# A change to a kernel

A Trainium2 kernel in raw Bass. Each change is traced through the code before it is run; then its result is given, and at the end why.

## The inputs

From the reference program:

~~~python
kernel_name = 'mk_early_fusion_d1_tok_img768_r4_66c0dc'
~~~

The reference program's inputs, by name, type and shape:

~~~text
x: float32 [16, 3, 128, 128]
txt: float32 [16, 32, 192]
L0_tok_conv_w: float32 [192, 3, 16, 16]
L0_tok_conv_b: float32 [192]
L0_tok_wq: float32 [192, 192]
L0_tok_bq: float32 [192]
L0_tok_wk: float32 [192, 192]
L0_tok_bk: float32 [192]
L0_tok_wv: float32 [192, 192]
L0_tok_bv: float32 [192]
L0_tok_wo: float32 [192, 192]
L0_tok_bo: float32 [192]
L0_attn_W_in: float32 [192, 768]
L0_attn_conv_w: float32 [4, 1, 384]
L0_attn_conv_b: float32 [384]
L0_attn_W_x: float32 [384, 80]
L0_attn_W_dt: float32 [48, 384]
L0_attn_b_dt: float32 [384]
L0_attn_A_log: float32 [384, 16]
L0_attn_D_param: float32 [384]
L0_attn_W_out: float32 [384, 192]
L0_ffn_w_in: float32 [1024, 192]
L0_ffn_g_in: float32 [192]
L0_ffn_w_out: float32 [192, 512]
L0_ffn_g_out: float32 [512]
~~~

## The kernel

This version passes the check below. Parts that the changes do not touch are left out, as marked.

~~~python
from contextlib import ExitStack
import math
import concourse.bass as bass
from concourse import mybir
F32 = mybir.dt.float32
BF16 = mybir.dt.bfloat16
ALU = mybir.AluOpType
ACT = mybir.ActivationFunctionType
AX = mybir.AxisListType
NB, NP, NT = 16, 64, 32
L = NP + NT
D = 192
F = 96
HEADS, HD = 12, 16
HPT = F // HD
KT = 6
PAIRS = NB // 2
GP = 512
DI, CT = 384, 3
NS = 16
RANK = 48
HB = NB // 2
HT = HB * L
FH = 512
KW = 4
MAGIC = 12582912.0
SMALL_T = 2.0 ** -8
LN_EPS, RMS_EPS, Q_EPS = 1e-5, 1e-6, 1e-5
HALF_LN_GUARD = 0.5 * 12.0 * math.log(10.0)
A_LOG_TOP = 80.0
QB = 4
QT = QB * L
NQ = NB // QB
PAIR = 2
BLOCK = NS // PAIR
QSTEPS = 3 * BLOCK
STEPS = NQ * QSTEPS
VRING, GRING = 6, 4
A_LOG_LOW = -80.0
EDGE_DECAY = 256.0
SCORES0_AT = 2
STEP = CT * QT
PW = PAIR * QT
VECTOR_C = (1, 4, 6)
MIXER = dict(stats=-34, root=-33, xn=-32, turn=-31, turned=-30, xi0=-30, xi1=-29, xi2=-29, tap0=-29, tap1=-28, tap2=-28,
             conv0=-28, conv1=-27, conv2=-26, z0=-15, z1=-14, z2=-13, tz0=-14, tz1=-13, tz2=-12, zs0=-13, zs1=-12, zs2=-11,
             tu=-25, us=-22, x=-22, x_out=-21, dt0=-21, dt1=-20, dt2=-19, dto0=-20, dto1=-19, dto2=-18, exps=-17, logs=-16,
             series_a=-15, series_b=-13, select=-14, larger=-11, total=-9, times_u=-8, later=-6, edges=-4)
FFN = dict(yg0=-15, yg1=-7, yg2=1, out0=2, out1=3, add0=3, add1=4, spread=5, root_in=6, center=6, gain_in=7, max_in=9,
           scale_in=10, quant_in=11, q1=12, q1_out=13, mean_square=23, scale_out=25, quant_out0=26, quant_out1=27,
           q2a=27, q2b=28, q2_out0=28, q2_out1=29, f2a=29, f2b=30, finish0=30, finish1=31)
for b in range(QB):
    FFN.update({"gate%d" % b: 13 + b, "tanh%d" % b: 14 + b, "silu%d" % b: 15 + b, "up%d" % b: 16 + b, "times%d" % b: 17 + b,
                "square%d" % b: 18 + b, "gain%d" % b: 19 + b, "max%d" % b: 21 + b})
AT = {(name, q): QSTEPS * q + r for q in range(1, NQ) for name, r in MIXER.items()}
AT.update({(name, q): QSTEPS * (q + 1) + r for q in range(NQ) for name, r in FFN.items()})
FIRST_MIXER = dict(stats=-6, root=-6, xn=-5, turn=-5, turned=-4, xi0=-3, xi1=-2, xi2=-2, tap0=0, tap1=0, tap2=1,
                   conv0=1, conv1=1, conv2=2, z0=12, z1=13, z2=14, tz0=13, tz1=14, tz2=15, zs0=14, zs1=15, zs2=16,
                   tu=3, us=5, x=5, x_out=6, dt0=6, dt1=7, dt2=8, dto0=7, dto1=8, dto2=9, exps=10, logs=11,
                   series_a=12, series_b=14, select=13, larger=15, total=18, times_u=19, later=21, edges=22)
AT.update({(name, 1): g for name, g in FIRST_MIXER.items()})
AT.update({("plus1", 0): 2, ("later1", 0): 2, ("times_u1", 0): 3, ("edges1", 0): 4,
           ("plus2", 0): 5, ("later2", 0): 7, ("times_u2", 0): 8, ("edges2", 0): 9})
FIRST_STEP, LAST_STEP = -6, STEPS + 32
def due(name, g):
    return [q for q in range(NQ) if AT.get((name, q)) == g]
SCALAR_WORK = dict(xn=4, turned=2, tap0=1, tap1=1, tap2=1, tz0=1, tz1=1, tz2=1, tu=2, x_out=1, dto0=2, dto1=2, dto2=2,
                   exps=2, logs=6, quant_in=4, q1_out=2, tanh0=1, tanh1=1, tanh2=1, tanh3=1, square0=1, square1=1,
                   square2=1, square3=1, quant_out0=2, quant_out1=2, q2_out0=2, q2_out1=2)
def scalar_work(g):
    return sum(n for name, n in SCALAR_WORK.items() for q in due(name, g))
PE_JOBS = (("turn", (("turn", 0), ("turn", 1))), ("xi0", (("xi", 0),)), ("xi1", (("xi", 1),)), ("xi2", (("xi", 2),)),
           ("z0", (("z", 0),)), ("z1", (("z", 1),)), ("z2", (("z", 2),)), ("x", (("x", 0),)),
           ("dt0", (("dt", 0),)), ("dt1", (("dt", 1),)), ("dt2", (("dt", 2),)), ("out0", (("out", 0),)), ("out1", (("out", 1),)),
           ("q1", (("q1", 0), ("q1", 1))),
           ("gate0", (("gate", 0),)), ("gate1", (("gate", 1),)), ("gate2", (("gate", 2),)), ("gate3", (("gate", 3),)),
           ("up0", (("up", 0),)), ("up1", (("up", 1),)), ("up2", (("up", 2),)), ("up3", (("up", 3),)),
           ("q2a", (("q2", 0), ("q2", 1))), ("q2b", (("q2", 2), ("q2", 3))), ("f2a", (("f2", 0),)), ("f2b", (("f2", 1),)))
LAST_READ = {"turn0": "turned", "turn1": "turned", "x0": "x_out", "q10": "q1_out", "q11": "q1_out",
             "q20": "q2_out0", "q21": "q2_out0", "q22": "q2_out1", "q23": "q2_out1", "f20": "finish0", "f21": "finish1"}
for i in range(QB):
    LAST_READ.update({"xi%d" % i: "conv%d" % i, "z%d" % i: "zs%d" % i, "dt%d" % i: "dto%d" % i, "out%d" % i: "add%d" % i,
                      "gate%d" % i: "silu%d" % i, "up%d" % i: "times%d" % i})
JOBS = [("turn", 0, 0), ("turn", 0, 1), ("xi", 0, 0), ("xi", 0, 1), ("xi", 0, 2), ("z", 0, 0), ("z", 0, 1), ("z", 0, 2),
        ("x", 0, 0), ("dt", 0, 0), ("dt", 0, 1), ("dt", 0, 2)]
FRONT_JOBS = len(JOBS)
for g in range(FIRST_STEP, LAST_STEP):
    for stage, jobs in PE_JOBS:
        for q in due(stage, g):
            JOBS += [(kind, q, i) for kind, i in jobs]
WIDE_FROM = JOBS.index(("out", NQ - 1, 0))
ORDINAL = {key: sum(k[0] == key[0] for k in JOBS[:i + 1]) for i, key in enumerate(JOBS)}
def banks_of_jobs():
    last, of, before = {}, {}, {}
    for i, key in enumerate(JOBS):
        open_ = range(6, 8) if i < FRONT_JOBS else range(5, 8) if i < WIDE_FROM else range(8)
        left = AT.get((LAST_READ["%s%d" % (key[0], key[2])], key[1]), FIRST_STEP - FRONT_JOBS + i)
        of[key] = min(open_, key=lambda k: last.get(k, (FIRST_STEP - 99, k)))
        before[key] = last[of[key]][2] if of[key] in last else None
        last[of[key]] = (left, i, key)
    return of, before
BANK_OF, BEFORE = banks_of_jobs()
def early_fusion(nc, x_cols, txt, cw, vec96, wq, wk, wv, wo, bo, vec128, w_in, w_xd, w_xbc, w_dt, w_out,
                 f_in, f_out, g_in, g_out, cst, out):
    bc_dram = nc.dram_tensor("bc_rows", (NQ, NS, 2, QT), F32).ap()
    with ExitStack() as ctx:
        def sb(name, shape, dt=F32):
            return ctx.enter_context(nc.sbuf_tensor(name, shape, dt))
        sems = {}
        def sem(name):
            if name not in sems:
                sems[name] = ctx.enter_context(nc.semaphore(name))
            return sems[name]
        CST = sb("cst_sb", [128, 262])
        ident, headmask = CST[:, 0:128], CST[0:F, 256:262]
        v128 = sb("v128", [128, 69])
        convw = v128[:, 0:12].rearrange("p (m k) -> p m k", k=KW)
        convb, bdt, dpar = v128[:, 12:15], v128[:, 15:18], v128[:, 18:21]
        alog = v128[:, 21:69]
        Aneg = sb("Aneg", [128, NS, CT])
        Ahalf = sb("Ahalf", [128, NS, CT])
        edge = sb("edge", [128, CT])
        guard = sb("guard", [128, 1])
        magic = sb("magic", [128, 2])
        minus_half = sb("minus_half", [128, QB])
        minus_one = sb("minus_one", [128, QB])
        eighth = sb("eighth", [128, 128])
        diagD = sb("diagD", [128, CT, 128])
        v96 = sb("v96", [F, 8])
        w_in_sb = sb("w_in_sb", [F, 2, 2 * DI])
        w_x_sb = sb("w_x_sb", [128, CT, F])
        w_dt_sb = sb("w_dt_sb", [RANK, DI])
        w_out_sb = sb("w_out_sb", [128, CT, D])
        f_in_q = sb("f_in_q", [F, 2, 2 * FH], BF16)
        f_out_q = sb("f_out_q", [128, 4, D], BF16)
        g_in_bc = sb("g_in_bc", [F, D])
        g_out_bc = sb("g_out_bc", [F, FH])
        bo_bc = sb("bo_bc", [NP, D])
        ones = sb("ones", [128, 128])
        wsum = sb("wsum", [128, 2])
        wmean = sb("wmean", [128, 2])
        wscale = sb("wscale", [128, 2])
        bst = sb("bst", [L, QB, 6])
        bmv = sb("bmv", [L, QB, 2])
        rstd = sb("rstd", [L, QB])
        nmr = sb("nmr", [L, QB])
        h = sb("h", [L, NB, D])
        bc = sb("bc", [128, BLOCK, PAIR, 2, QT])
        keep = sb("keep", [128, QT])
        SLOTS, RINGS = 0, 10 * STEP
        MIX = RINGS + (VRING + GRING) * PW
        REST = MIX + STEP + 2 * QB * D + QT
        BIG = REST + 7024
        big = sb("big", [128, BIG])
        used = [0]
        def carve(n, lanes=128, at=None):
            if at is not None:
                used[0] = at
            a = used[0]
            used[0] += n
            assert used[0] <= BIG, used[0]
            return big[0:lanes, a:a + n]
        def tile3(n=CT, at=None):
            return carve(n * QT, at=at).rearrange("p (m t) -> p m t", m=n)
        used[0] = SLOTS
        u, delta, later, du, sres = ([None, None] for _ in range(5))
# ... lines 167 to 170 left out
        pres = tile3(at=MIX)
        xn = carve(QB * D, L).rearrange("p (b c) -> p b c", b=QB)
# ... lines 173 to 202 left out
        y2T = carve(QB * 4 * L // 2).bitcast(BF16).rearrange("p (s g t) -> p s g t", s=QB, g=4)
        def part(slots, q, m=slice(0, CT)):
            return slots[q % 2][:, m]
        PS = ctx.enter_context(nc.psum_tensor("PS", [128, 8 * 512], F32))
        def bank(i, n=1):
            return PS[:, 512 * i:512 * (i + n)]
        y_sum = bank(0)[:, 0:QT]
        def states(g):
            return bank(1 + 2 * (g % 2), 2)[:, 0:PW]
        def state_of(g, e):
            return states(g)[:, QT * e:QT * (e + 1)]
        def place(g):
            return g // QSTEPS, g // BLOCK % CT, g % BLOCK
        def on_vector(g):
            return g % BLOCK in VECTOR_C
        def count(vector, g):
            return sum(on_vector(k) == vector for k in range(g + 1))
        def rows_of(g, s):
            return bc[:, g % BLOCK, :, s, :]
        def pair(ap):
            return ap.rearrange("p (e t) -> p e t", e=PAIR)
        values_out, turned_out = bank(4)[:, 0:HEADS * (HD + 1)], bank(4)[0:F, 256:512]
        project_out = bank(5)[0:NP, 0:2 * D]
        def job_bank(*key):
            return bank(BANK_OF[key])
        def job_here(engine, kind, q, i):
            engine.wait_ge(sem("job_" + kind), ORDINAL[kind, q, i])
        def job_left(engine, kind, q, i):
            engine.wait_ge(sem("left_" + kind), ORDINAL[kind, q, i])
        def released(engine, g):
            if on_vector(g):
                engine.wait_ge(sem("c_vector"), count(True, g))
            else:
                engine.wait_ge(sem("guarded"), count(False, g))
        def summed_ready(engine, g):
            if on_vector(g):
                engine.wait_ge(sem("c_vector"), count(True, g))
            else:
                engine.wait_ge(sem("c_pool"), count(False, g))
        def delta_of(q, m):
            return m + 1 if q == 0 else CT + q
        LOADS = {"x1": 1, "cw": 1, "v": 3, "qkv": 3, "wo": 2, "txt": 1, "ffn": 2, "mix": 5, "g": 2}
# ... lines 245 to 247 left out
            def load(name, dst, src):
                sp.dma_start(dst, src).then_inc(sem("ld_" + name), 16)
# ... lines 250 to 271 left out
            def store(q):
                sp.wait_ge(sem("left_f2"), ORDINAL["f2", q, 1])
                sp.dma_start(out[QB * q:QB * (q + 1)].rearrange("b l d -> l b d"),
                             h[:, QB * q:QB * (q + 1), :]).then_inc(sem("out_stored"), 16)
# ... lines 276 to 294 left out
        def _(pool):
            P = nc.gpsimd
            chain = [0]
            def link(ins):
                chain[0] += 1
                ins.then_inc(sem("pool_chain"), 1)
                pool.wait_ge(sem("pool_chain"), chain[0])
# ... lines 302 to 308 left out
            def block_keys(p):
                hf, c = p // 4, (p % 4) * 128
                pool.wait_ge(sem("qkv_sb"), 8 if hf == 0 else 12)
                if p >= 2:
                    pool.wait_ge(sem("s_ps"), p - 1)
                P.tensor_tensor(
                    kbd[:, p % 2],
                    kT[:, hf, :, c:c + 128].unsqueeze(2).broadcast_to([F, 2, HPT, 128]),
                    headmask.unsqueeze(1).unsqueeze(3).broadcast_to([F, 2, HPT, 128]),
                    ALU.mult).then_inc(sem("kbd_ready"), 1)
            def root(q):
                pool.wait_ge(sem("var_b"), q + 1)
                link(P.tensor_scalar(rstd[:, :], bmv[:, :, 1], 1.0, LN_EPS, ALU.mult, ALU.add))
                link(P.tensor_tensor(rstd[:, :], rstd[:, :], minus_half[0:L, :], ALU.pow))
                link(P.tensor_tensor(nmr[:, :], bmv[:, :, 0], rstd[:, :], ALU.mult))
                P.tensor_scalar(nmr[:, :], nmr[:, :], -1.0, 0.0, ALU.mult, ALU.add).then_inc(sem("norm_b"), 1)
            def series_a(q, m=slice(0, CT)):
                P.tensor_scalar(part(du, q, m), part(later, q, m), -0.5, 1.0, ALU.mult, ALU.add).then_inc(sem("half_series"), 1)
            def series_b(q, m=slice(0, CT)):
                P.tensor_tensor(part(du, q, m), part(du, q, m), part(later, q, m), ALU.mult).then_inc(sem("series_ready"), 1)
            def times_u(q, m=slice(0, CT)):
                pool.wait_ge(sem("delta_ready"), delta_of(q, m if q == 0 else 0))
                P.tensor_tensor(part(du, q, m), part(delta, q, m), part(u, q, m), ALU.mult).then_inc(sem("du_ready"), 1)
            def edges(q, m):
                pool.wait_ge(sem("later_ready"), CT * q + m + 1)
                pool.wait_ge(sem("du_ready"), delta_of(q, m))
                pool.wait_ge(sem("edge_ready"), 1)
                P.tensor_tensor(part(delta, q, m).rearrange("p (b l) -> p b l", b=QB)[:, :, 0], ones[:, 0:QB],
                                edge[:, m:m + 1].broadcast_to([128, QB]), ALU.mult).then_inc(sem("edges_in"), 1)
            def times_b(g):
                q, m, j = place(g)
                if m == 0:
                    pool.wait_ge(sem("bc_here%d" % j), 16 * (q + 1))
                if j == 0:
                    pool.wait_ge(sem("du_ready"), delta_of(q, m))
                if g >= VRING:
                    pool.wait_ge(sem("y_acc"), g - VRING + 1)
                P.tensor_tensor(pair(vR[:, g % VRING]), part(du, q, m).unsqueeze(1).broadcast_to([128, PAIR, QT]),
                                rows_of(g, 0), ALU.mult).then_inc(sem("v_ready"), 1)
            def times_c(g):
                pool.wait_ge(sem("guarded"), count(False, g))
                v = pair(vR[:, g % VRING])
                P.tensor_tensor(v, v, rows_of(g, 1), ALU.mult).then_inc(sem("c_pool"), 1)
            def root_in(q):
                S = st[:, q]
                pool.wait_ge(sem("var_ready"), q + 1)
                link(P.tensor_scalar(S[:, 2], dmv[:, q, :, 1], 1.0 + RMS_EPS, RMS_EPS * LN_EPS, ALU.mult, ALU.add))
                link(P.tensor_tensor(S[:, 2], S[:, 2], minus_half[0:L, :], ALU.pow))
            def center(q):
                if q:
                    job_here(pool, "q1", q - 1, 1)
                P.tensor_tensor(xq, h[:, QB * q:QB * (q + 1), :], dmv[:, q, :, 0:1].broadcast_to([L, QB, D]),
                                ALU.subtract).then_inc(sem("centered"), 1)
            def gain_in(q):
                pool.wait_ge(sem("ld_g"), 16 * LOADS["g"])
                pool.wait_ge(sem("centered"), q + 1)
                P.tensor_tensor(xq, xq, g_in_bc[:, :].unsqueeze(1).broadcast_to([L, QB, D]), ALU.mult
                                ).then_inc(sem("xg_ready"), 1)
            def scale_in(q):
                S = st[:, q]
                pool.wait_ge(sem("max_in"), q + 1)
                link(P.tensor_tensor(S[:, 4], S[:, 3], S[:, 2], ALU.mult))
                link(P.tensor_scalar(S[:, 4], S[:, 4], Q_EPS, 1.0, ALU.max, ALU.mult))
                link(P.tensor_tensor(S[:, 5], S[:, 4], minus_one[0:L, :], ALU.pow))
                link(P.tensor_tensor(S[:, 6], S[:, 5], S[:, 2], ALU.mult))
                P.tensor_scalar(S[:, 6], S[:, 6], 127.0, 0.0, ALU.mult, ALU.add).then_inc(sem("q1_scale"), 1)
                link(P.tensor_scalar(S[:, 8], S[:, 4], wmean[0:L, 0:1], 1.0 / 127.0, ALU.mult, ALU.mult))
                P.tensor_scalar(S[:, 18], S[:, 8], 0.5, 0.0, ALU.mult, ALU.add).then_inc(sem("half_scale"), 1)
                link(P.tensor_tensor(S[:, 17], S[:, 8], S[:, 8], ALU.mult))
                link(P.tensor_scalar(S[:, 17], S[:, 17], 0.5, 0.0, ALU.mult, ALU.add))
            def gain_out(q, b):
                pool.wait_ge(sem("sq_done"), QB * q + b + 1)
                P.tensor_tensor(yf[:, b], yf[:, b], g_out_bc[:, :], ALU.mult).then_inc(sem("yg_ready"), 1)
            def mean_square(q):
                S = st[:, q]
                pool.wait_ge(sem("sq_done"), QB * q + QB)
                link(P.tensor_tensor(S[:, 12], S[:, 17], S[:, 17], ALU.mult))
                link(P.tensor_tensor(S[:, 11], S[:, 12], S[:, 9], ALU.mult))
                link(P.tensor_scalar(S[:, 11], S[:, 11], 1.0 / FH, RMS_EPS, ALU.mult, ALU.add))
                link(P.tensor_tensor(S[:, 11], S[:, 11], minus_half[0:L, :], ALU.pow))
                link(P.tensor_tensor(S[:, 12], S[:, 11], S[:, 17], ALU.mult))
            def scale_out(q):
                S = st[:, q]
# ... lines 392 to 399 left out
            def beside(g):
                for q in due("root", g):
                    root(q)
                for q in due("series_a", g):
                    pool.wait_ge(sem("tt_ready"), delta_of(q, 0))
                    series_a(q)
                for q in due("series_b", g):
                    pool.wait_ge(sem("half_series"), delta_of(q, 0))
                    series_b(q)
                for q in due("times_u", g):
# ... lines 410 to 456 left out
        def _(pe):
            def mm(o_, l_, r_, start, stop):
                return pe.matmul(o_, l_, r_, start=start, stop=stop)
            pe.wait_ge(sem("ld_cw"), 16 * LOADS["cw"])
# ... lines 461 to 470 left out
            pe.wait_ge(sem("wsum_ready"), 1)
            mm(bank(7)[:, 0:2], ones[:, :], wsum[:, :], True, True).then_inc(sem("wsum_ps"), 1)
            pe.wait_ge(sem("ld_qkv"), 16 * LOADS["qkv"])
            at = 4
# ... lines 475 to 511 left out
            def turn_prob(p):
                pe.wait_ge(sem("p_ready"), p + 1)
                if p:
                    pe.wait_ge(sem("pT_sb"), p)
                for g in range(6):
                    ins = pe.transpose(bank(2, 2)[:, 128 * g:128 * g + 128], prob[:, p % 2, 128 * g:128 * g + 128],
                                       ident)
                ins.then_inc(sem("pT_ps"), 1)
# ... lines 520 to 532 left out
            def turn_out(p):
                pe.wait_ge(sem("ao_ready"), p + 1)
                if p:
                    pe.wait_ge(sem("aoT_sb"), p)
                for m in range(2):
                    ins = pe.transpose(turned_out[:, 128 * m:128 * m + 128], ao[:, p % 2, F * m:F * (m + 1)], ident)
                ins.then_inc(sem("aoT_ps"), 1)
# ... lines 540 to 550 left out
            issued = [0]
            def begin(*key):
                assert JOBS[issued[0]] == key, (JOBS[issued[0]], key)
                issued[0] += 1
                before = BEFORE[key]
                if before:
                    job_left(pe, *before)
                elif JOBS.index(key) >= WIDE_FROM:
                    pe.wait_ge(sem("yg_done"), CT * NQ)
                elif BANK_OF[key] == 5:
                    pe.wait_ge(sem("h_sb"), PAIRS)
                return job_bank(*key)
            def done(ins, kind):
                ins.then_inc(sem("job_" + kind), 1)
            def turn(q):
                pe.wait_ge(sem("xn_ready"), q + 1)
                for m in range(2):
                    o_ = begin("turn", q, m)
                    for b in range(QB):
                        ins = pe.transpose(o_[0:F, L * b:L * b + L], xn[:, b, F * m:F * (m + 1)], ident[0:L, 0:L])
                    done(ins, "turn")
            def in_proj(kind, q, j):
                if q == 0 and kind == "xi" and j == 0:
                    pe.wait_ge(sem("ld_mix"), 16 * LOADS["mix"])
                job_left(pe, "turn", q, 1)
                o_ = begin(kind, q, j)
                c = 128 * j + (DI if kind == "z" else 0)
                for m in range(2):
                    ins = mm(o_[:, 0:QT], w_in_sb[:, m, c:c + 128], xnT[:, m, :], m == 0, m == 1)
                done(ins, kind)
            def x_proj(q):
                pe.wait_ge(sem("u_ready"), q + 1)
                o_ = begin("x", q, 0)
                for m in range(CT):
                    ins = mm(o_[0:F, 0:QT], w_x_sb[:, m, :], part(u, q, m), m == 0, m == CT - 1)
                done(ins, "x")
            def dt_proj(q, m):
                job_left(pe, "x", q, 0)
                o_ = begin("dt", q, m)
                done(mm(o_[:, 0:QT], w_dt_sb[:, 128 * m:128 * m + 128], xd, True, True), "dt")
            def out_proj(q, j):
                pe.wait_ge(sem("yg_done"), CT * (q + 1))
                o_ = begin("out", q, j)
                for b2 in range(2):
                    t = L * (2 * j + b2)
                    for m in range(CT):
                        ins = mm(o_[0:L, D * b2:D * b2 + D], part(sres, q, m)[:, t:t + L], w_out_sb[:, m, :],
                                 m == 0, m == CT - 1)
                done(ins, "out")
            def turn_q1(q, j):
                pe.wait_ge(sem("q1_ready"), 2 * q + j + 1)
                o_ = begin("q1", q, j)[0:F, 0:4 * L].rearrange("p (b m t) -> p b m t", b=2, m=2)
                for b in range(2):
                    for m in range(2):
                        ins = pe.transpose(o_[:, b, m, :], xq[:, 2 * j + b, F * m:F * (m + 1)], ident[0:L, 0:L])
                done(ins, "q1")
            def ffn_in(kind, q, b):
                job_left(pe, "q1", q, b // 2)
                o_ = begin(kind, q, b)
                c = FH if kind == "gate" else 0
                for m in range(2):
                    ins = mm(o_[0:L, :], qTb[:, b, m, :], f_in_q[:, m, c:c + FH], m == 0, m == 1)
                done(ins, kind)
            def turn_q2(q, b):
                pe.wait_ge(sem("q2_ready"), QB * q + b + 1)
                o_ = begin("q2", q, b)
                for g in range(4):
                    ins = pe.transpose(o_[:, L * g:L * (g + 1)], yq[:, b, 128 * g:128 * g + 128], ident[0:L, 0:L])
                done(ins, "q2")
            def ffn_out(q, j):
                job_left(pe, "q2", q, 2 * j + 1)
                o_ = begin("f2", q, j)
                for b2 in range(2):
                    for g in range(4):
                        ins = mm(o_[0:L, D * b2:D * b2 + D], y2T[:, 2 * j + b2, g, :], f_out_q[:, g, :],
                                 g == 0, g == 3)
                done(ins, "f2")
            def sum_y(g):
                q, m, j = place(g)
                if j == 0:
                    if g:
                        pe.wait_ge(sem("yg_done"), g // BLOCK)
                    pe.matmul(y_sum, diagD[:, m, :], part(u, q, m), start=True, stop=False, skip_group_check=True)
                summed_ready(pe, g)
                for e in range(PAIR):
                    ins = pe.matmul(y_sum, eighth[:, :], vR[:, g % VRING, QT * e:QT * (e + 1)], start=False, stop=True,
                                    skip_group_check=True)
                ins.then_inc(sem("y_acc"), 1)
            def beside(g):
                for q in due("turn", g):
                    turn(q)
                for kind in ("xi", "z"):
                    for j in range(CT):
                        for q in due("%s%d" % (kind, j), g):
                            in_proj(kind, q, j)
                for q in due("x", g):
                    x_proj(q)
                for m in range(CT):
                    for q in due("dt%d" % m, g):
                        dt_proj(q, m)
                for j in range(2):
                    for q in due("out%d" % j, g):
                        out_proj(q, j)
                for q in due("q1", g):
                    turn_q1(q, 0)
                    turn_q1(q, 1)
                for kind in ("gate", "up"):
                    for b in range(QB):
                        for q in due("%s%d" % (kind, b), g):
                            ffn_in(kind, q, b)
                for q in due("q2a", g):
                    turn_q2(q, 0)
                    turn_q2(q, 1)
# ... lines 664 to 709 left out
        def _(act):
            A = nc.scalar
# ... lines 712 to 716 left out
            at = 0
            def evac(dst, bias):
                nonlocal at
                act.wait_ge(sem("qkv_ps"), at + 1)
                A.activation(dst, bank(at % 8)[0:F, :], ACT.Identity, bias=bias).then_inc(sem("qkv_sb"), 1)
                at += 1
            for hf in range(2):
# ... lines 724 to 731 left out
            for hf in range(2):
                for s in range(2):
                    act.wait_ge(sem("qkv_ps"), at + 1)
                    for par in range(2):
                        lanes = slice(64 * par, 64 * par + 64)
                        b0 = 8 * hf + 4 * s
                        ins = A.activation(
                            vbd[lanes, b0:b0 + 4, :, 17 * par:17 * par + HD],
                            bank(at % 8)[lanes, 0:4 * F].rearrange("p (b g c) -> p b g c", b=4, g=6), ACT.Copy)
                    ins.then_inc(sem("qkv_sb"), 1)
                    at += 1
            def normed(q):
                act.wait_ge(sem("norm_b"), q + 1)
                if q:
                    job_here(act, "turn", q - 1, 1)
                for b in range(QB):
                    ins = A.activation(xn[:, b, :], h[:, QB * q + b, :], ACT.Identity, bias=nmr[:, b:b + 1],
                                       scale=rstd[:, b:b + 1])
                ins.then_inc(sem("xn_ready"), 1)
            def turned(q):
                for m in range(2):
                    job_here(act, "turn", q, m)
                    A.activation(xnT[:, m, :], job_bank("turn", q, m)[0:F, 0:QT], ACT.Copy).then_inc(sem("left_turn"), 1)
            def first_tap(q, j):
                job_here(act, "xi", q, j)
                if q >= 2:
                    act.wait_ge(sem("y_acc"), QSTEPS * (q - 2) + BLOCK * j + 1)
                    act.wait_ge(sem("du_ready"), delta_of(q - 2, j))
                A.activation(part(u, q, j), job_bank("xi", q, j)[:, 0:QT], ACT.Identity, bias=convb[:, j:j + 1],
                             scale=convw[:, j, KW - 1:KW]).then_inc(sem("tap_ready"), 1)
            def tanh_z(q, j):
                job_here(act, "z", q, j)
                if q >= 2:
                    job_here(act, "out", q - 2, 1)
                A.activation(part(sres, q, j), job_bank("z", q, j)[:, 0:QT], ACT.Tanh, scale=0.5).then_inc(sem("tz_ready"), 1)
            def tanh_u(q):
                job_left(act, "xi", q, CT - 1)
                if q >= 2:
                    act.wait_ge(sem("v_ready"), QSTEPS * (q - 1))
                A.activation(part(du, q), part(u, q), ACT.Tanh, scale=0.5).then_inc(sem("tu_ready"), 1)
            def x_out(q):
                job_here(act, "x", q, 0)
                if q:
                    act.wait_ge(sem("bc_stored"), 32 * q)
                A.activation(xdbc[:, :], job_bank("x", q, 0)[0:F, 0:QT], ACT.Identity, scale=0.5).then_inc(sem("left_x"), 1)
                job_left(act, "x", q, 0)
                for s in range(2):
                    act.dma_start(bc_dram[q, :, s, :], xdbc[64 + NS * s:64 + NS * (s + 1), :]
                                  ).then_inc(sem("bc_stored"), 16)
            def dt_out(q, m):
                job_here(act, "dt", q, m)
                if q:
                    act.wait_ge(sem("delta_ready"), delta_of(q - 1, CT - 1))
                A.activation(pres[:, m, :], job_bank("dt", q, m)[:, 0:QT], ACT.Relu, bias=bdt[:, m:m + 1])
                A.activation(part(later, q, m), job_bank("dt", q, m)[:, 0:QT], ACT.Abs, bias=bdt[:, m:m + 1]
                             ).then_inc(sem("left_dt"), 1)
            def exps(q, m=slice(0, CT)):
                job_left(act, "dt", q, m if q == 0 else CT - 1)
                A.activation(part(later, q, m), part(later, q, m), ACT.Exp, scale=-1.0).then_inc(sem("tt_ready"), 1)
            def logs(q, m=slice(0, CT)):
                act.wait_ge(sem("tt_ready"), delta_of(q, m if q == 0 else 0))
                A.activation(part(delta, q, m), part(later, q, m), ACT.Ln, bias=1.0).then_inc(sem("lg_ready"), 1)
            def decay(g):
                q, m, j = place(g)
                if j == 0:
                    act.wait_ge(sem("edges_in"), CT * q + m + 1)
                if g >= 2:
                    released(act, g - 2)
                for e in range(PAIR):
                    ins = A.activation(state_of(g, e), part(delta, q, m), ACT.Exp, scale=Aneg[:, PAIR * j + e, m:m + 1])
                ins.then_inc(sem("a_ready"), 1)
# ... lines 803 to 812 left out
            def quant_in(q):
                act.wait_ge(sem("q1_scale"), q + 1)
                for b in range(QB):
                    ins = A.activation(xq[:, b, :], xq[:, b, :], ACT.Identity, bias=magic[0:L, 0:1],
                                       scale=st[:, q, 6, b:b + 1])
                    if b % 2:
                        ins.then_inc(sem("q1_ready"), 1)
            def q1_out(q):
                if q:
                    job_here(act, "up", q - 1, QB - 1)
                for j in range(2):
                    job_here(act, "q1", q, j)
                    A.activation(qTb[:, 2 * j:2 * j + 2].rearrange("p b m t -> p (b m t)"),
                                 job_bank("q1", q, j)[0:F, 0:4 * L], ACT.Identity, bias=magic[0:F, 1:2]
                                 ).then_inc(sem("left_q1"), 1)
            def tanh_gate(q, b):
                job_here(act, "gate", q, b)
                if b == 0:
                    act.wait_ge(sem("half_scale"), q + 1)
                if q:
                    job_here(act, "q2", q - 1, b)
                A.activation(sg[:, b, :], job_bank("gate", q, b)[0:L, :], ACT.Tanh, scale=st[:, q, 18, b:b + 1]
                             ).then_inc(sem("tg_ready"), 1)
            def square(q, b):
                job_left(act, "up", q, b)
                if QB * q + b >= 2:
                    act.wait_ge(sem("sq_done"), QB * q + b - 1)
                A.activation(sq[:, b % 2], yf[:, b, :], ACT.Square, accum_out=st[:, q, 9, b:b + 1]
                             ).then_inc(sem("sq_done"), 1)
            def quant_out(q, b):
                act.wait_ge(sem("q2_scale"), q + 1)
                job_left(act, "up", q, QB - 1)
                A.activation(yq[:, b, :], yf[:, b, :], ACT.Identity, bias=magic[0:L, 0:1], scale=st[:, q, 15, b:b + 1]
                             ).then_inc(sem("q2_ready"), 1)
            def q2_out(q, b):
                if q and b == 0:
                    job_here(act, "f2", q - 1, 1)
                job_here(act, "q2", q, b)
                A.activation(y2T[:, b].rearrange("p g t -> p (g t)"), job_bank("q2", q, b)[:, 0:4 * L], ACT.Identity,
                             bias=magic[:, 1:2]).then_inc(sem("left_q2"), 1)
            def beside(g):
                for q in due("xn", g):
                    normed(q)
                for q in due("turned", g):
                    turned(q)
                for j in range(CT):
                    for q in due("tap%d" % j, g):
                        first_tap(q, j)
                for j in range(CT):
                    for q in due("tz%d" % j, g):
                        tanh_z(q, j)
                for q in due("tu", g):
                    tanh_u(q)
                for q in due("x_out", g):
                    x_out(q)
                for m in range(CT):
                    for q in due("dto%d" % m, g):
                        dt_out(q, m)
                for q in due("exps", g):
                    exps(q)
                for q in due("logs", g):
                    logs(q)
                for q in due("quant_in", g):
                    quant_in(q)
# ... lines 877 to 944 left out
            for g in range(LAST_STEP):
                if g + 1 < STEPS:
                    decay(g + 1)
                upto = min(STEPS, g + (1 if scalar_work(g) >= 4 else 3), guarded + 2)
                while guarded < upto:
                    guards(guarded)
# ... lines 951 to 953 left out
        def _(dve):
            V = nc.vector
            chain = [0]
            def link(ins):
                chain[0] += 1
                ins.then_inc(sem("dve_chain"), 1)
                dve.wait_ge(sem("dve_chain"), chain[0])
            V.memset(ones[:, :], 1.0)
            V.memset(guard[:, :], HALF_LN_GUARD)
            V.memset(magic[:, 0:1], MAGIC)
            V.memset(magic[:, 1:2], -MAGIC)
            link(V.memset(keep[:, :], 1.0))
            link(V.memset(keep[:, :].rearrange("p (b l) -> p b l", b=QB)[:, :, L - 1:L], 0.0))
            link(V.memset(wsum[:, :], 0.0))
            dve.wait_ge(sem("ld_v"), 16 * LOADS["v"])
            av = Aneg[:, :, :].rearrange("p n m -> p (n m)")
            V.tensor_scalar(av, alog, A_LOG_TOP, A_LOG_LOW, ALU.min, ALU.max).then_inc(sem("alog_ready"), 1)
            for m in range(CT):
                V.tensor_scalar(diagD[:, m, :], ident, dpar[:, m:m + 1], 0.25, ALU.mult, ALU.mult)
            V.tensor_scalar(eighth[:, :], ident, 0.125, None, ALU.mult)
            dve.wait_ge(sem("ld_ffn"), 16 * LOADS["ffn"])
            V.tensor_reduce(wsum[0:F, 0:1], f_in_raw, AX.X, ALU.add, apply_absolute_value=True)
            V.tensor_reduce(wsum[:, 1:2], f_out_raw, AX.X, ALU.add, apply_absolute_value=True
                            ).then_inc(sem("wsum_ready"), 1)
            dve.wait_ge(sem("expA"), 1)
            link(V.tensor_scalar(av, av, -1.0, None, ALU.mult))
            V.tensor_scalar(Ahalf[:, :, :].rearrange("p n m -> p (n m)"), av, 0.5, None, ALU.mult)
            link(V.tensor_reduce(edge[:, :], Aneg[:, :, :].rearrange("p n m -> p m n"), AX.X, ALU.max))
            link(V.reciprocal(edge[:, :], edge[:, :]))
            V.tensor_scalar(edge[:, :], edge[:, :], -EDGE_DECAY, None, ALU.mult).then_inc(sem("edge_ready"), 1)
            dve.wait_ge(sem("wsum_ps"), 1)
            V.tensor_scalar(wmean[:, 0:1], bank(7)[:, 0:1], 1.0 / (2 * FH * D), Q_EPS, ALU.mult, ALU.max)
            V.tensor_scalar(wmean[:, 1:2], bank(7)[:, 1:2], 1.0 / (FH * D), Q_EPS, ALU.mult, ALU.max
                            ).then_inc(sem("wmean_ready"), 1)
            dve.wait_ge(sem("wmean_ready"), 1)
            link(V.reciprocal(wscale[:, :], wmean[:, :]))
            for raw, n, lanes, i, quantized in ((f_in_raw, 2048, F, 0, f_in_q[:, :, :]), (f_out_raw, 768, 128, 1, f_out_q[:, :, :])):
                tmp = f_tmp[0:lanes, 0:n]
                link(V.tensor_scalar(tmp, raw, wscale[0:lanes, i:i + 1], MAGIC, ALU.mult, ALU.add))
                link(V.tensor_scalar(tmp, tmp, MAGIC, -1.0, ALU.subtract, ALU.max))
                link(V.tensor_scalar(quantized.rearrange("p m n -> p (m n)"), tmp, 1.0, None, ALU.min))
            dve.wait_ge(sem("ld_wo"), 16 * LOADS["wo"])
            def softmax_in(p):
# ... lines 997 to 1006 left out
            def softmax_out(p):
                ov = values_out.rearrange("p (h c) -> p h c", c=HD + 1)
                dve.wait_ge(sem("o_ps"), p + 1)
                link(V.reciprocal(rden[:, p % 2, :], ov[:, :, HD]))
                if p >= 2:
                    dve.wait_ge(sem("aoT_ps"), p - 1)
                V.tensor_tensor(ao[:, p % 2].rearrange("p (h d) -> p h d", d=HD), ov[:, :, 0:HD],
                                rden[:, p % 2, :].unsqueeze(2).broadcast_to([128, HEADS, HD]), ALU.mult
                                ).then_inc(sem("ao_ready"), 1)
            def add_bo(p):
                dve.wait_ge(sem("wo_ps"), p + 1)
                V.tensor_tensor(h[0:NP, 2 * p:2 * p + 2, :], project_out.rearrange("p (b c) -> p b c", b=2),
                                bo_bc[:, :].unsqueeze(1).broadcast_to([NP, 2, D]), ALU.add).then_inc(sem("h_sb"), 1)
            def spread_b(q):
                if q == 0:
# ... lines 1022 to 1030 left out
                ins.then_inc(sem("var_b"), 1)
            def conv(q, j):
                job_here(dve, "xi", q, j)
                xi = job_bank("xi", q, j)[:, 0:QT].rearrange("p (b l) -> p b l", b=QB)
                xv = part(u, q, j).rearrange("p (b l) -> p b l", b=QB)
                dve.wait_ge(sem("tap_ready"), CT * q + j + 1)
                for s in range(1, KW):
                    ins = V.scalar_tensor_tensor(xv[:, :, s:L], xi[:, :, 0:L - s], convw[:, j, KW - 1 - s:KW - s],
                                                 xv[:, :, s:L], ALU.mult, ALU.add)
                    if s < KW - 1:
                        link(ins)
                ins.then_inc(sem("left_xi"), 1)
            def silu_z(q, j):
                job_here(dve, "z", q, j)
                dve.wait_ge(sem("tz_ready"), CT * q + j + 1)
                V.scalar_tensor_tensor(part(sres, q, j), part(sres, q, j), 1.0, job_bank("z", q, j)[:, 0:QT],
                                       ALU.add, ALU.mult).then_inc(sem("left_z"), 1)
            def silu_u(q):
                dve.wait_ge(sem("tu_ready"), q + 1)
                V.scalar_tensor_tensor(part(u, q), part(du, q), 1.0, part(u, q), ALU.add, ALU.mult
                                       ).then_inc(sem("u_ready"), 1)
            def select(q, m=slice(0, CT)):
                dve.wait_ge(sem("lg_ready"), delta_of(q, m if q == 0 else 0))
                V.scalar_tensor_tensor(part(delta, q, m), part(later, q, m), SMALL_T, part(delta, q, m),
                                       ALU.is_ge, ALU.mult).then_inc(sem("selected"), 1)
            def larger(q, m=slice(0, CT)):
                dve.wait_ge(sem("selected"), delta_of(q, m if q == 0 else 0))
                dve.wait_ge(sem("series_ready"), delta_of(q, m if q == 0 else 0))
                V.tensor_tensor(part(delta, q, m), part(du, q, m), part(delta, q, m), ALU.max).then_inc(sem("softplus_t"), 1)
            def total(q, m=slice(0, CT)):
                dve.wait_ge(sem("softplus_t"), delta_of(q, m if q == 0 else 0))
                V.tensor_tensor(part(delta, q, m), pres[:, m, :], part(delta, q, m), ALU.add).then_inc(sem("delta_ready"), 1)
            def sum_later(q, m):
                dve.wait_ge(sem("delta_ready"), delta_of(q, m))
                V.tensor_tensor_scan(part(later, q, m)[:, ::-1], keep[:, ::-1], part(delta, q, m)[:, ::-1],
                                     0.0, ALU.mult, ALU.add).then_inc(sem("later_ready"), 1)
            def scan(g):
                h_ = states(g)
                dve.wait_ge(sem("a_ready"), g + 1)
                dve.wait_ge(sem("v_ready"), g + 1)
                V.tensor_tensor_scan(h_, h_, vR[:, g % VRING], 0.0, ALU.mult, ALU.add).then_inc(sem("scan_done"), 1)
            def guard_states(g):
                dve.wait_ge(sem("g_ready"), g + 1)
                dve.wait_ge(sem("scan_done"), g + 1)
                if on_vector(g):
                    V.scalar_tensor_tensor(states(g), gR[:, g % GRING], 1.0, states(g), ALU.add, ALU.mult
                                           ).then_inc(sem("guarded_here"), 1)
                else:
                    V.scalar_tensor_tensor(vR[:, g % VRING], gR[:, g % GRING], 1.0, states(g), ALU.add, ALU.mult
                                           ).then_inc(sem("guarded"), 1)
            def times_c(g):
                dve.wait_ge(sem("guarded_here"), count(True, g))
                dve.wait_ge(sem("bc_here%d" % (g % BLOCK)), 16 * (g // QSTEPS + 1))
                V.tensor_tensor(pair(vR[:, g % VRING]), pair(states(g)), rows_of(g, 1), ALU.mult).then_inc(sem("c_vector"), 1)
            def gate(q, m):
                dve.wait_ge(sem("y_acc"), QSTEPS * q + BLOCK * (m + 1))
                job_left(dve, "z", q, m)
                V.tensor_tensor(part(sres, q, m), y_sum, part(sres, q, m), ALU.mult).then_inc(sem("yg_done"), 1)
            def add_out(q, j):
                b = QB * q + 2 * j
                job_here(dve, "out", q, j)
                V.tensor_tensor(h[:, b:b + 2, :], job_bank("out", q, j)[0:L, 0:2 * D].rearrange("p (b c) -> p b c", b=2),
                                h[:, b:b + 2, :], ALU.add).then_inc(sem("left_out"), 1)
            def spread(q):
                job_left(dve, "out", q, 1)
                for b in range(QB):
                    ins = V.bn_stats(dst[:, b, :], h[:, QB * q + b, :])
                link(ins)
                for b in range(QB):
                    ins = V.bn_aggr(dmv[:, q, b, :], dst[:, b, :])
                ins.then_inc(sem("var_ready"), 1)
            def max_in(q):
                dve.wait_ge(sem("xg_ready"), q + 1)
                V.tensor_reduce(st[:, q, 3], xq, AX.X, ALU.max, apply_absolute_value=True).then_inc(sem("max_in"), 1)
            def silu_gate(q, b):
                dve.wait_ge(sem("tg_ready"), QB * q + b + 1)
                V.scalar_tensor_tensor(sg[:, b, :], sg[:, b, :], 1.0, job_bank("gate", q, b)[0:L, :], ALU.add, ALU.mult
                                       ).then_inc(sem("left_gate"), 1)
            def times_up(q, b):
                job_here(dve, "up", q, b)
                job_left(dve, "gate", q, b)
                if q:
                    dve.wait_ge(sem("q2_ready"), QB * (q - 1) + b + 1)
                V.tensor_tensor(yf[:, b, :], job_bank("up", q, b)[0:L, :], sg[:, b, :], ALU.mult).then_inc(sem("left_up"), 1)
            def max_out(q, b):
                dve.wait_ge(sem("yg_ready"), QB * q + b + 1)
                V.tensor_reduce(st[:, q, 10, b:b + 1], yf[:, b, :], AX.X, ALU.max, apply_absolute_value=True
                                ).then_inc(sem("max_done"), 1)
            def finish(q, j):
                job_here(dve, "f2", q, j)
                dve.wait_ge(sem("out_scale"), q + 1)
                for b2 in range(2):
                    b = 2 * j + b2
                    ins = V.scalar_tensor_tensor(h[:, QB * q + b, :], job_bank("f2", q, j)[0:L, D * b2:D * b2 + D],
                                                 st[:, q, 16, b:b + 1], h[:, QB * q + b, :], ALU.mult, ALU.add)
                ins.then_inc(sem("left_f2"), 1)
# ... lines 1127 to 1218 left out
    def tiles(w, k):
        w = np.asarray(w)
        return np.ascontiguousarray(w.reshape(k, w.shape[0] // k, -1).transpose(1, 0, 2))
    def cols(v, k):
        v = np.asarray(v)
        return v.reshape(k, -1).T
# ... lines 1225 to 1256 left out
def kernel(**inputs):
# ... lines 1258 to 1263 left out
    for name, a in _lay_out(**inputs).items():
        a = _np.ascontiguousarray(a)
        arrays[f"in_{name}_dram"] = a
        args.append(nc.dram_tensor(f"in_{name}_dram", a.shape, _mybir.dt.from_np(a.dtype), kind="ExternalInput").ap())
    out = nc.dram_tensor("out_0_dram", (16, 96, 192), _mybir.dt.float32, kind="ExternalOutput").ap()
# ... lines 1269 to 1272 left out
~~~

## The check

Each version is built for the chip and then run in the instruction-level simulator with its race detector on. The run must end, and the outputs must be finite and agree with the reference within bounds. A version can fail by a data race, a semaphore race, a deadlock, NaN or inf, wrong values, a read of memory that it has not written, or a refusal by the build. The simulator fills memory that was never written with NaN and refuses most reads of bytes that still belong to an earlier tile.

## Change 1, to the kernel above

~~~diff
--- before.py
+++ after.py
@@ -43,8 +43,8 @@
 PW = PAIR * QT
 VECTOR_C = (1, 4, 6)
 MIXER = dict(stats=-34, root=-33, xn=-32, turn=-31, turned=-30, xi0=-30, xi1=-29, xi2=-29, tap0=-29, tap1=-28, tap2=-28,
-             conv0=-28, conv1=-27, conv2=-26, z0=-15, z1=-14, z2=-13, tz0=-14, tz1=-13, tz2=-12, zs0=-13, zs1=-12, zs2=-11,
-             tu=-25, us=-22, x=-22, x_out=-21, dt0=-21, dt1=-20, dt2=-19, dto0=-20, dto1=-19, dto2=-18, exps=-17, logs=-16,
+             cv0=-28, cv1=-27, cv2=-26, uo0=-27, uo1=-26, uo2=-25, z0=-15, z1=-14, z2=-13, tz0=-14, tz1=-13, tz2=-12, zs0=-13, zs1=-12, zs2=-11,
+             tu=-24, us=-22, x=-22, x_out=-21, dt0=-21, dt1=-20, dt2=-19, dto0=-20, dto1=-19, dto2=-18, exps=-17, logs=-16,
              series_a=-15, series_b=-13, select=-14, larger=-11, total=-9, times_u=-8, later=-6, edges=-4)
 FFN = dict(yg0=-15, yg1=-7, yg2=1, out0=2, out1=3, add0=3, add1=4, spread=5, root_in=6, center=6, gain_in=7, max_in=9,
            scale_in=10, quant_in=11, q1=12, q1_out=13, mean_square=23, scale_out=25, quant_out0=26, quant_out1=27,
@@ -54,23 +54,24 @@
                 "square%d" % b: 18 + b, "gain%d" % b: 19 + b, "max%d" % b: 21 + b})
 AT = {(name, q): QSTEPS * q + r for q in range(1, NQ) for name, r in MIXER.items()}
 AT.update({(name, q): QSTEPS * (q + 1) + r for q in range(NQ) for name, r in FFN.items()})
-FIRST_MIXER = dict(stats=-6, root=-6, xn=-5, turn=-5, turned=-4, xi0=-3, xi1=-2, xi2=-2, tap0=0, tap1=0, tap2=1,
-                   conv0=1, conv1=1, conv2=2, z0=12, z1=13, z2=14, tz0=13, tz1=14, tz2=15, zs0=14, zs1=15, zs2=16,
-                   tu=3, us=5, x=5, x_out=6, dt0=6, dt1=7, dt2=8, dto0=7, dto1=8, dto2=9, exps=10, logs=11,
-                   series_a=12, series_b=14, select=13, larger=15, total=18, times_u=19, later=21, edges=22)
+FIRST_MIXER = dict(stats=-6, root=-6, xn=-5, turn=-5, turned=-4, xi0=5, xi1=6, xi2=6, tap0=6, tap1=6, tap2=7,
+                   cv0=7, cv1=7, cv2=8, uo0=7, uo1=8, uo2=8, z0=12, z1=13, z2=14, tz0=13, tz1=14, tz2=15, zs0=14, zs1=15, zs2=16,
+                   tu=9, us=10, x=10, x_out=11, dt0=11, dt1=12, dt2=13, dto0=12, dto1=13, dto2=14, exps=15, logs=16,
+                   series_a=16, series_b=17, select=18, larger=18, total=18, times_u=19, later=21, edges=22)
 AT.update({(name, 1): g for name, g in FIRST_MIXER.items()})
 AT.update({("plus1", 0): 2, ("later1", 0): 2, ("times_u1", 0): 3, ("edges1", 0): 4,
            ("plus2", 0): 5, ("later2", 0): 7, ("times_u2", 0): 8, ("edges2", 0): 9})
 FIRST_STEP, LAST_STEP = -6, STEPS + 32
 def due(name, g):
     return [q for q in range(NQ) if AT.get((name, q)) == g]
-SCALAR_WORK = dict(xn=4, turned=2, tap0=1, tap1=1, tap2=1, tz0=1, tz1=1, tz2=1, tu=2, x_out=1, dto0=2, dto1=2, dto2=2,
+SCALAR_WORK = dict(xn=4, turned=2, tap0=1, tap1=1, tap2=1, uo0=1, uo1=1, uo2=1, tz0=1, tz1=1, tz2=1, tu=2, x_out=1, dto0=2, dto1=2, dto2=2,
                    exps=2, logs=6, quant_in=4, q1_out=2, tanh0=1, tanh1=1, tanh2=1, tanh3=1, square0=1, square1=1,
                    square2=1, square3=1, quant_out0=2, quant_out1=2, q2_out0=2, q2_out1=2)
 def scalar_work(g):
     return sum(n for name, n in SCALAR_WORK.items() for q in due(name, g))
 PE_JOBS = (("turn", (("turn", 0), ("turn", 1))), ("xi0", (("xi", 0),)), ("xi1", (("xi", 1),)), ("xi2", (("xi", 2),)),
            ("z0", (("z", 0),)), ("z1", (("z", 1),)), ("z2", (("z", 2),)), ("x", (("x", 0),)),
+           ("cv0", (("cv", 0),)), ("cv1", (("cv", 1),)), ("cv2", (("cv", 2),)),
            ("dt0", (("dt", 0),)), ("dt1", (("dt", 1),)), ("dt2", (("dt", 2),)), ("out0", (("out", 0),)), ("out1", (("out", 1),)),
            ("q1", (("q1", 0), ("q1", 1))),
            ("gate0", (("gate", 0),)), ("gate1", (("gate", 1),)), ("gate2", (("gate", 2),)), ("gate3", (("gate", 3),)),
@@ -79,7 +80,7 @@
 LAST_READ = {"turn0": "turned", "turn1": "turned", "x0": "x_out", "q10": "q1_out", "q11": "q1_out",
              "q20": "q2_out0", "q21": "q2_out0", "q22": "q2_out1", "q23": "q2_out1", "f20": "finish0", "f21": "finish1"}
 for i in range(QB):
-    LAST_READ.update({"xi%d" % i: "conv%d" % i, "z%d" % i: "zs%d" % i, "dt%d" % i: "dto%d" % i, "out%d" % i: "add%d" % i,
+    LAST_READ.update({"xi%d" % i: "tap%d" % i, "cv%d" % i: "uo%d" % i, "z%d" % i: "zs%d" % i, "dt%d" % i: "dto%d" % i, "out%d" % i: "add%d" % i,
                       "gate%d" % i: "silu%d" % i, "up%d" % i: "times%d" % i})
 JOBS = [("turn", 0, 0), ("turn", 0, 1), ("xi", 0, 0), ("xi", 0, 1), ("xi", 0, 2), ("z", 0, 0), ("z", 0, 1), ("z", 0, 2),
         ("x", 0, 0), ("dt", 0, 0), ("dt", 0, 1), ("dt", 0, 2)]
@@ -126,6 +127,7 @@
         minus_one = sb("minus_one", [128, QB])
         eighth = sb("eighth", [128, 128])
         diagD = sb("diagD", [128, CT, 128])
+        diagW = sb("diagW", [128, CT, KW, 128])
         v96 = sb("v96", [F, 8])
         w_in_sb = sb("w_in_sb", [F, 2, 2 * DI])
         w_x_sb = sb("w_x_sb", [128, CT, F])
@@ -578,6 +580,16 @@
                 for m in range(2):
                     ins = mm(o_[:, 0:QT], w_in_sb[:, m, c:c + 128], xnT[:, m, :], m == 0, m == 1)
                 done(ins, kind)
+            def conv(q, j):
+                if q == 1:
+                    pe.wait_ge(sem("taps_set"), 1)
+                job_left(pe, "xi", q, j)
+                o_ = begin("cv", q, j)[:, 0:QT].rearrange("p (b l) -> p b l", b=QB)
+                xi = pres[:, j].rearrange("p (b l) -> p b l", b=QB)
+                for s in range(KW):
+                    ins = pe.matmul(o_[:, :, s:L], diagW[:, j, KW - 1 - s, :], xi[:, :, 0:L - s], start=s == 0,
+                                    stop=s == KW - 1, skip_group_check=True)
+                done(ins, "cv")
             def x_proj(q):
                 pe.wait_ge(sem("u_ready"), q + 1)
                 o_ = begin("x", q, 0)
@@ -645,6 +657,9 @@
                             in_proj(kind, q, j)
                 for q in due("x", g):
                     x_proj(q)
+                for j in range(CT):
+                    for q in due("cv%d" % j, g):
+                        conv(q, j)
                 for m in range(CT):
                     for q in due("dt%d" % m, g):
                         dt_proj(q, m)
@@ -754,18 +769,29 @@
                     A.activation(xnT[:, m, :], job_bank("turn", q, m)[0:F, 0:QT], ACT.Copy).then_inc(sem("left_turn"), 1)
             def first_tap(q, j):
                 job_here(act, "xi", q, j)
+                A.activation(part(u, q, j), job_bank("xi", q, j)[:, 0:QT], ACT.Identity, bias=convb[:, j:j + 1],
+                             scale=convw[:, j, KW - 1:KW]).then_inc(sem("tap_ready"), 1)
+            def xi_out(q, j):
+                job_here(act, "xi", q, j)
+                act.wait_ge(sem("delta_ready"), delta_of(q - 1, CT - 1))
+                A.activation(pres[:, j, :], job_bank("xi", q, j)[:, 0:QT], ACT.Copy).then_inc(sem("left_xi"), 1)
+            def u_out(q, j):
+                job_here(act, "cv", q, j)
                 if q >= 2:
                     act.wait_ge(sem("y_acc"), QSTEPS * (q - 2) + BLOCK * j + 1)
                     act.wait_ge(sem("du_ready"), delta_of(q - 2, j))
-                A.activation(part(u, q, j), job_bank("xi", q, j)[:, 0:QT], ACT.Identity, bias=convb[:, j:j + 1],
-                             scale=convw[:, j, KW - 1:KW]).then_inc(sem("tap_ready"), 1)
+                A.activation(part(u, q, j), job_bank("cv", q, j)[:, 0:QT], ACT.Identity, bias=convb[:, j:j + 1]
+                             ).then_inc(sem("left_cv"), 1)
             def tanh_z(q, j):
                 job_here(act, "z", q, j)
                 if q >= 2:
                     job_here(act, "out", q - 2, 1)
                 A.activation(part(sres, q, j), job_bank("z", q, j)[:, 0:QT], ACT.Tanh, scale=0.5).then_inc(sem("tz_ready"), 1)
             def tanh_u(q):
-                job_left(act, "xi", q, CT - 1)
+                if q == 0:
+                    job_left(act, "xi", q, CT - 1)
+                else:
+                    job_left(act, "cv", q, CT - 1)
                 if q >= 2:
                     act.wait_ge(sem("v_ready"), QSTEPS * (q - 1))
                 A.activation(part(du, q), part(u, q), ACT.Tanh, scale=0.5).then_inc(sem("tu_ready"), 1)
@@ -857,7 +883,10 @@
                     turned(q)
                 for j in range(CT):
                     for q in due("tap%d" % j, g):
-                        first_tap(q, j)
+                        xi_out(q, j)
+                for j in range(CT):
+                    for q in due("uo%d" % j, g):
+                        u_out(q, j)
                 for j in range(CT):
                     for q in due("tz%d" % j, g):
                         tanh_z(q, j)
@@ -971,6 +1000,10 @@
             for m in range(CT):
                 V.tensor_scalar(diagD[:, m, :], ident, dpar[:, m:m + 1], 0.25, ALU.mult, ALU.mult)
             V.tensor_scalar(eighth[:, :], ident, 0.125, None, ALU.mult)
+            for m in range(CT):
+                for k in range(KW):
+                    ins = V.tensor_scalar(diagW[:, m, k, :], ident, convw[:, m, k:k + 1], None, ALU.mult)
+            ins.then_inc(sem("taps_set"), 1)
             dve.wait_ge(sem("ld_ffn"), 16 * LOADS["ffn"])
             V.tensor_reduce(wsum[0:F, 0:1], f_in_raw, AX.X, ALU.add, apply_absolute_value=True)
             V.tensor_reduce(wsum[:, 1:2], f_out_raw, AX.X, ALU.add, apply_absolute_value=True
~~~

### Trace

**Step 1. Hunks in order.**
- MIXER drops the keys `conv0..2`. It gains `cv0..2` (-28, -27, -26) and `uo0..2` (-27, -26, -25), and `tu` moves to -24.
- FIRST_MIXER moves q = 1 later: xi 5, 6, 6; tap 6, 6, 7; cv 7, 7, 8; uo 7, 8, 8; tu 9; x 10; dt 11..13; exps 15; logs 16; series 16 and 17; select, larger and total all 18.
- SCALAR_WORK gains `uo`. PE_JOBS gains `cv` after `x`. LAST_READ of `xi` becomes `tap`, and that of `cv` becomes `uo`.
- `diagW` is new: [128, 3, 4, 128] fp32.
- TensorE gains `conv`: it reads `pres` and `diagW`, writes a job bank and raises `job_cv`.
- ScalarE gains `xi_out` (writes `pres`, raises `left_xi`) and `u_out` (writes `u`, raises `left_cv`). `tanh_u` waits on `left_cv` for q ≥ 1, and `beside` calls both new functions.
- VectorE fills `diagW` and raises `taps_set`.

**Step 2. Does space hold?** Per partition, in words:
- STEP = 1152, so RINGS = 11520, MIX = 19200, REST = 22272 and BIG = 29296.
- CST to diagD come to 953, and v96 to w_out to 2792 (8+1536+288+384+576). The quantized weights are 1408, the broadcast rows 896, ones 128, the w-sums 6 and the statistics 40.
- h is 3072, bc 12288 and keep 384.

That is 21967 + 29296 = 51263 words, or 205052 bytes. `diagW` adds 1536 words (6144 bytes), giving 211196. The Trainium skill's SBUF page gives about 208 KiB usable, so about 1,600 bytes remain before padding. Rounding about a dozen small tensors up to 32 bytes costs a few hundred. The printed carves end in `big`. Any `sb` in the omitted lines 173 to 202 is unseen, so the margin is thin but positive.

**Step 3. Who fills `diagW`, and is it complete?** Twelve `V.tensor_scalar(diagW[:, m, k, :], ident, convw[:, m, k:k + 1], ...)` follow `dve.wait_ge(sem("ld_v"), 48)` and the `diagD` fills from the same `ident`. The last one raises `taps_set`. VectorE is a strict FIFO, so the last completion covers the earlier ones. `conv` waits for it at q = 1, and later q follow on the same queue. All operands are fp32 in SBUF with one pointer scalar, which is legal.

**Step 4. Is the convolution the same sum?** The old code used tap KW-1 at shift 0 plus bias, then `convw[KW-1-s]` at shift s. The new code multiplies by `diagW[:, j, KW - 1 - s, :]`, a diagonal and so its own transpose, with input `xi[:, :, 0:L - s]` and output `o_[:, :, s:L]`. For s = 3, 4 × 93 columns land at 3..95 of each batch. s = 0 covers all 384 columns with `start`, so every later column has its bit set and adds. The bias enters once, in `u_out`. 384 columns fit one bank. No other group is open in that bank, since `begin` waits for its previous job. The values agree.

**Step 5. Does VectorE still convolve q ≥ 1?** Its step loop is left out. If it looks up `due("conv%d")`, the key is absent and yields nothing. The q = 0 front end is not in AT and still needs `first_tap` and the VectorE `conv`, both of which remain. `tap_ready` then counts 1..3 for q = 0 only, matching `CT * q + j + 1`.

**Step 6. Is `left_xi`, raised by two engines, safe?** VectorE gives 1..3. ScalarE gives 4 at `xi_out(1, 0)`, after `delta_ready` ≥ `delta_of(0, 2)` = 3. That total depends on u, x and dt of q = 0, so on all three VectorE increments. `left_cv` and `job_cv` start with ordinal 1 at (cv, 1, 0), each with one incrementing engine.

**Step 7. Is `pres` raced?** Its earlier readers are the `total(q-1)` additions. `xi_out` waits for 3 at q = 1, 4 at q = 2 and 5 at q = 3, each the full count. `conv` waits `job_left(pe, "xi", q, j)`. The next writer is `dt_out`, which follows job dt, then left_x, job x, u_ready, tu_ready, left_cv of j = 2 and finally job_cv. TensorE matmuls complete in order, so all three convolutions have read `pres` by then.

**Step 8. Is `u` raced?** `u_out(2, j)` waits for `y_acc` ≥ 1, 9 and 17 and for `du_ready` ≥ `delta_of(0, j)` = j + 1. These cover the diagD matmul and times_u of q = 0. x_proj(0) lies further back on the chain. `tanh_u` waits for `left_cv` of j = 2 before reading. Its write of `du` keeps the `v_ready` wait, 24 at q = 2. The slot-1 first use moves from step 0 to step 7, behind more waits.

**Step 9. Do JOBS and the TensorE order agree?** PE_JOBS runs turn, xi, z, x, cv, dt, out. TensorE's `beside` runs the same, with cv between x and dt. The `begin` assertion holds.

**Step 10. Can bank choice lock at q = 1?** After the front jobs, turn takes banks 5 and 6. Then:
- xi0 takes 7 (left 6), xi1 takes 5 (6), xi2 takes 6 (7).
- cv0 takes 7, cv1 takes 5, cv2 takes 6, each behind the matching xi.
- x takes 7 (11), dt0 takes 5 (12), z0 takes 6 (14), dt1 takes 7 (13), z1 takes 5 (15).
- dt2 at 13 takes 7, waiting for dto1, which ScalarE issues at step 13 from job dt1 of step 12.
- z2 at 14 takes 6, waiting for zs0 of VectorE step 14, fed by tz0 of 13.

Neither awaited action needs the waiting matmul. The ring dependency is `y_acc` ≥ g - 5, which leaves slack. `xi_out(1)` at step 6 needs total m = 2 from VectorE step 5.

**Step 11. A middle trip, q = 3.** At 41, turn0 and turn1 take the banks of gate2 and up0, and up1 takes gate3's. At 42, xi0 follows turn0 and up2 follows turn1. At 43, xi1 follows up1, xi2 follows xi0 (left by tap0, step 43) and up3 follows up2. At 44, cv0 takes xi1's bank, whose exit is `xi_out(3, 1)` of ScalarE step 44 and needs only job xi from 43. cv1 follows xi2, and cv2 follows up3. `total(2)` is at 39, before tap0 at 43. No cycle shows.

**Step 12. The crowded step 18.** select waits on logs (16), larger on series_b (17), total on `softplus_t`. All three are on VectorE in step 18, so its step loop must take select, larger, total in that order. That loop is left out, and the printed lines show no contrary order. ScalarE's exps at 15 precede Pool's series_a at 16, and times_u at 19 follows total.

**Step 13. Weighing.** The riskiest new access is ScalarE writing `pres` for the convolution input. `act.wait_ge(sem("delta_ready"), delta_of(q - 1, CT - 1))` closes it in front, and the left_cv to dt chain closes it behind. Remaining doubts are the space margin of about 1,600 bytes and the unseen order at step 18. No printed line leads to a fault, so a pass is the forecast.

Verdict before the run: it passes the check (chance of passing: 72 in 100).

### Result

The version passed the check. It also gave the right result on a Trainium2 chip.

## Why change 1 passed

A near version deadlocked:

~~~text
DeadlockException: Deadlock detected!
simulate(): machine quiescent with 10 timeline(s) still parked — deadlock:
  Core 0: DVE waits for ACT, ACT waits for DVE.
  Core 0: DVE is stuck at I-3610 (EventSemaphore, just before kernel.py:1104): a_ready (Sem205) is 2 and must be >= 3. ACT I-2502 (Activation, kernel.py:827) would add 1, but comes 4 instructions after I-2496, where ACT is stuck; 93 more instructions would add to it.
  Core 0: ACT is stuck at I-2496 (Activation, kernel.py:777): delta_ready (Sem136) is 1 and must be >= 3. DVE I-3618 (TensorTensor, kernel.py:1095) would add 1, but comes 5 instructions after I-3610, where DVE is stuck; 4 more instructions would add to it.
[cut]
~~~

From that version to this one:

~~~diff
--- before.py
+++ after.py
@@ -55,8 +55,8 @@
 AT = {(name, q): QSTEPS * q + r for q in range(1, NQ) for name, r in MIXER.items()}
 AT.update({(name, q): QSTEPS * (q + 1) + r for q in range(NQ) for name, r in FFN.items()})
-FIRST_MIXER = dict(stats=-6, root=-6, xn=-5, turn=-5, turned=-4, xi0=-3, xi1=-2, xi2=-2, tap0=0, tap1=0, tap2=1,
-                   cv0=1, cv1=1, cv2=2, uo0=1, uo1=2, uo2=3, z0=12, z1=13, z2=14, tz0=13, tz1=14, tz2=15, zs0=14, zs1=15, zs2=16,
-                   tu=3, us=5, x=5, x_out=6, dt0=6, dt1=7, dt2=8, dto0=7, dto1=8, dto2=9, exps=10, logs=11,
-                   series_a=12, series_b=14, select=13, larger=15, total=18, times_u=19, later=21, edges=22)
+FIRST_MIXER = dict(stats=-6, root=-6, xn=-5, turn=-5, turned=-4, xi0=5, xi1=6, xi2=6, tap0=6, tap1=6, tap2=7,
+                   cv0=7, cv1=7, cv2=8, uo0=7, uo1=8, uo2=8, z0=12, z1=13, z2=14, tz0=13, tz1=14, tz2=15, zs0=14, zs1=15, zs2=16,
+                   tu=9, us=10, x=10, x_out=11, dt0=11, dt1=12, dt2=13, dto0=12, dto1=13, dto2=14, exps=15, logs=16,
+                   series_a=16, series_b=17, select=18, larger=18, total=18, times_u=19, later=21, edges=22)
 AT.update({(name, 1): g for name, g in FIRST_MIXER.items()})
 AT.update({("plus1", 0): 2, ("later1", 0): 2, ("times_u1", 0): 3, ("edges1", 0): 4,
~~~

The place most easily broken is the new reuse of `pres` as convolution input. `xi_out(1, j)` writes `pres[:, j, :]`, which at q = 0 only `total(0, j)` reads, but its wait asks for every q = 0 `total`: it carries `act.wait_ge(sem("delta_ready"), delta_of(q - 1, CT - 1))`, which is 3 at q = 1. VectorE produces the second and third of those at `("plus1", 0): 2` and `("plus2", 0): 5`. ScalarE is in order, and `decay(g + 1)` shares its stream.

The near version had `tap0=0`. In ScalarE's step 0 `xi_out` waits for 3 while `delta_ready` is 1. `decay(2)`, issued in the next trip, stays behind it. VectorE stands at `scan(2)` with `a_ready` 2 of 3, and the next `total` is 5 instructions further on. The message prints both halves of that cycle.

Here `tap0=6`. Before that wait ScalarE has issued the decays through g = 7, enough for VectorE to reach step 5 and its last q = 0 `total`. The later `cv`, `uo`, `tu`, `x` and `dt` keep the consumers behind the move. For q = 2 and 3 the printed steps already fit: `total(2)` is at 39 and `tap0` of q = 3 at 43. The deciding rule, a wait blocks what follows it on its engine, comes from the code and the message.

The trace in hindsight. The forecast was right. Step 10 decided it: "`xi_out(1)` at step 6 needs total m = 2 from VectorE step 5". Step 7 supplied the thresholds 3, 4 and 5. The space sum, 211196 bytes, and the bank walks of steps 10 and 11 recount correctly. One phrase in step 11 is false: `xi_out(3, 1)` "needs only job xi from 43"; it also waits for `delta_ready` ≥ 5, which `total(2)` at step 39 supplies. Steps 5 and 12 rested on VectorE's left-out step loop, and step 2 on unseen allocations. The pass settles, for this version, that the build finds the space and that step 18's order of select, larger and total does not block.

To carry over. When a staging buffer is reused under a wait placed in an in-order stream, compare the step of that wait with the step of the last increment it needs, and check that nothing queued behind the wait is needed to reach that increment. Do this separately for the first round, whose steps differ from the later ones.
